# A change to a kernel

A Trainium2 kernel in raw Bass. Each change is traced through the code before it is run; then its result is given, and at the end why.

## The inputs

The reference program's inputs, by name, type and shape:

~~~text
x: float32 [3125, 256]
src: int32 [50000]
dst: int32 [50000]
L0_gnn_W1_l: float32 [256, 256]
L0_gnn_W1_r: float32 [256, 256]
L0_gnn_b1: float32 [256]
L0_gnn_W2_l: float32 [256, 256]
L0_gnn_W2_r: float32 [256, 256]
L0_gnn_b2: float32 [256]
L0_ffn_router_w: float32 [8, 256]
L0_ffn_w1: float32 [8, 256, 256]
L0_ffn_b1: float32 [8, 256]
L0_ffn_w2: float32 [8, 256, 256]
L0_ffn_b2: float32 [8, 256]
~~~

## The kernel

This version passes the check below. Parts that the changes do not touch are left out, as marked.

~~~python
from contextlib import ExitStack
import concourse.bass as bass
from concourse import mybir
F32 = mybir.dt.float32
F16 = mybir.dt.float16
I32 = mybir.dt.int32
U32 = mybir.dt.uint32
ALU = mybir.AluOpType
ACT = mybir.ActivationFunctionType
AX = mybir.AxisListType
RMAX = bass.bass_isa.ReduceOp.max
P = 128
EPS = 1e-5
EXPONENT_AT = 23
def build(nc, x, src, dst, w1l, w1r, b1, w2l, w2r, b2, router_w, ew1, eb1, ew2, eb2, out):
    N, D = x.shape
    E = src.shape[0]
    KD = D // P
    NT = -(-N // P)
    LAST = N - (NT - 1) * P
    WD = 4
    KEYS = NT * WD
    GW = 8
    HALF = 4
    TILE_GROUPS = P // (GW * WD)
    NW = -(-N // (GW * WD)) * GW
    NGROUP = NW // GW
    WPP = 112
    NG = NW // WPP
    PARTS = ((0, 4), (4, NG))
    RUN = 125
    FIRSTS = 4
    CHUNK = FIRSTS * RUN
    NCH = E // CHUNK
    ALL_COLS = 400
    ALL_ROWS = E // ALL_COLS
    AC = NT * P
    NE = router_w.shape[0]
    TOPK = 2
    BATCH = 4
    AHEAD = BATCH - 1
    NB = (NT + AHEAD) // BATCH
    RING8 = 2 * BATCH
    REGION = N + P + (-(N + P)) % 16
    MAX_TILES = (TOPK * N) // P + NE
    MIN_TILES = (TOPK * N) // P
    YS_TILES = MAX_TILES + 1
    SPARE = YS_TILES - MIN_TILES
    MIN_PAIRS = (TOPK * N) // P // 2
    NTAB = MAX_TILES + 6
# ... lines 51 to 53 left out
    with ExitStack() as ctx:
        def sb(name, shape, dt):
            return ctx.enter_context(nc.sbuf_tensor(name, shape, dt))
        def sem(name):
            return ctx.enter_context(nc.semaphore(name))
        bank = [ctx.enter_context(nc.psum_tensor(f"bank{i}", [P, 512], F32)) for i in range(4, 8)]
        counts_ps = ctx.enter_context(nc.psum_tensor("counts_ps", [P, 4, 512], F32))
        z1_dram = nc.dram_tensor("z1_dram", (NT * P, D), F32, kind="Internal").ap()
        z2_dram = nc.dram_tensor("z2_dram", (NT * P, D), F32, kind="Internal").ap()
        y2_dram = nc.dram_tensor("y2_dram", (NT * P, 2 * D), F16, kind="Internal").ap()
        u_dram = nc.dram_tensor("u_dram", (NT * P, D), F32, kind="Internal").ap()
        xs_dram = nc.dram_tensor("xs_dram", (NE * REGION, D), F32, kind="Internal").ap()
        ys_dram = nc.dram_tensor("ys_dram", ((YS_TILES + SPARE) * P, D), F32, kind="Internal").ap()
# ... lines 67 to 81 left out
        rows = sb("rows", [P, 4 * D], F32)
        xt, nrm, nrm_t, zi = (rows[:, k * D:(k + 1) * D] for k in range(4))
        zt = sb("zt", [P, D], F32)
        yo = sb("yo", [P, 2 * D], F16)
# ... lines 86 to 102 left out
        STEP = 4
        STEPS = ALL_COLS // STEP
# ... lines 105 to 109 left out
        def early(shape, dt, parts=P):
            n = 1 if dt is F16 else 2
            for d in shape:
                n *= d
            a = adj_flat[0:parts, used[0]:used[0] + n].bitcast(dt)
            used[0] += n + n % 2
            assert used[0] <= NT * AC - AC
            return a.rearrange("p (a b) -> p a b", b=shape[1]) if len(shape) == 2 else a
# ... lines 118 to 150 left out
        def later(shape, dt, flat=onehots, used=oh_used):
            n = 1
            for d in shape:
                n *= d
            a = flat[:, used[0]:used[0] + 2 * n].bitcast(dt)
            used[0] += 2 * n
            if len(shape) == 2:
                a = a.rearrange("p (a b) -> p a b", b=shape[1])
            if len(shape) == 3:
                a = a.rearrange("p (a b c) -> p a b c", b=shape[1], c=shape[2])
            return a
# ... lines 162 to 176 left out
        before = later([BATCH + 1, NE], F32)
# ... lines 178 to 189 left out
        FREE_TILES = 2 * KD * D // P
        ew1_sb, ew2_sb, eb_sb = (adj[:, n * NE:(n + 1) * NE, 0:2 * KD * D].bitcast(F32) for n in range(3))
        assert 3 * NE <= NT and KD == 2
        def ew(of, e, k):
            return of[:, bass.ds(e, 1), k * D:(k + 1) * D].rearrange("p a n -> p (a n)")
# ... lines 195 to 197 left out
        def expert(shape, dt):
            n = 2
            for d in shape:
                n *= d
            if moe_used[0] % AC == 0:
                moe_used[0] += 2 * KD * D
            if moe_used[0] // AC != (moe_used[0] + n - 1) // AC:
                moe_used[0] = (moe_used[0] // AC + 1) * AC + 2 * KD * D
            assert moe_used[0] % AC + n <= AC
            return later(shape, dt, adj_flat, moe_used)
        def expert_y(shape, dt):
            a = later(shape, dt, y_flat, y_used)
            assert y_used[0] <= NT * 2 * D
            return a
        xe = [expert([D], F32) for _ in range(2)]
        xe_t = [expert([D], F32) for _ in range(2)]
        hb = [expert([D], F32) for _ in range(2)]
        ge = [expert([D], F32) for _ in range(2)]
        ge_t = [expert([D], F32) for _ in range(2)]
        ye = [expert([D], F32) for _ in range(2)]
        zero_t = expert_y([D], F32)
        cnt = expert([NE], F32)
        end_i = expert([NE], I32)
        nt_i = expert([NE], I32)
        nt_f = expert([NE], F32)
        cum = [expert([NE], F32) for _ in range(4)]
        jump = expert([NE], F32)
        first_row = expert([NE], F32)
        iota_j = key_t[:, 0:2 * NTAB].bitcast(I32)
        jf = expert([NTAB], F32)
        tab_e = expert([NTAB], F32)
        tab_r = expert([NTAB], F32)
        past = expert([NTAB], F32)
        past_all = expert([NE - 1, NTAB], F32)
        stay_all = expert([NE - 1, NTAB], F32)
        stay = expert([NTAB], F32)
        tab_ei = expert([NTAB // 2], I32)
        tab_ef = expert([NTAB], F32)
        tab_ri = expert([NTAB], I32)
        npair_i = expert([2], I32)
        ends_i = expert([2], I32)
        slots_f = expert([NB * BATCH * TOPK], F32)
        moved = expert([NB * BATCH * TOPK], F32)
        slots_y = expert([NB * BATCH, TOPK], U32)
        place_f = [expert([NB * BATCH * TOPK], F32) for _ in range(2)]
        RING = 3
        assert (NT - 1) % RING == 0
        yg = expert_y([RING * TOPK, D], F32)
        ug = expert_y([RING, D], F32)
        og = expert_y([RING, D], F32)
        gix = expert([RING, TOPK], U32)
        names = ["edges_in", "x_in", "w_in", "consts", "iota", "first_ge", "firsts", "chunk_ix", "chunk_in", "start_ix",
                 "run_in", "keys", "keys_tr", "keys_in", "onehot", "counted", "adj_in", "wsq", "wnorm", "wsum", "wroot",
                 "scaled", "var_in", "rstd_in", "normed", "nrm_tr", "nrm_t_in", "projected", "hi_in", "yz_in", "z_out",
                 "agg", "z_in", "h_in", "y2_out", "zx_taken", "sums_free", "logits_in", "tok_free", "node_in", "pad_ok", "flag_in", "flag_all",
                 "tri_in", "rw_in", "u_ready", "u_out", "logits", "top", "expd", "masks", "prefix", "slots",
                 "flag_out", "all_in", "all_free", "all_keys", "all_onehot", "all_counted", "all_open", "all_window", "all_kept",
                 "all_done", "deg_eq", "deg_counted", "all_degrees", "held", "pool_held", "pool_step", "z1_in", "table", "ends", "padded", "ys_padded", "zeros", "ew_in", "xe_in", "xe_tr", "xe_t_in", "hid", "hb_in", "ge_in", "ge_tr",
                 "ge_t_in", "ye_ps", "ye_in", "ye_out", "gix_in", "yg_in", "ug_in", "og_in", "og_out"]
        S = {n: sem(n) for n in names}
        NQ = 5
        y2_in = [sem(f"y2_in{c}") for c in range(NQ)]
        chain = sem("dve_chain")
        chunk_in = [sem(f"chunk_in{q}") for q in range(2)]
        run_in = [sem(f"run_in{q}") for q in range(2)]
        scattered = [sem(f"scattered{q}") for q in range(2)]
        xe_in = [sem(f"xe_in{h}") for h in range(2)]
        ye_out = [sem(f"ye_out{h}") for h in range(2)]
        sum_out_of = [sem(f"sum_out{q}") for q in range(RING)]
        yg_in = [sem(f"yg_in{q}") for q in range(RING)]
        ug_in = [sem(f"ug_in{q}") for q in range(RING)]
        block = ctx.enter_context(nc.Block())
        runs_src = src[0:E].rearrange("(p c) -> p c", c=RUN)
        runs_dst = dst[0:E].rearrange("(p c) -> p c", c=RUN)
        chunks = dst.rearrange("(p c) -> p c", c=CHUNK)
        runs_of_dst = dst.rearrange("(p c) -> p c", c=RUN)
        def tile_rows(ap, t):
            return ap[bass.ds(t * P, P), :]
        def pad_experts(engine, of):
            engine.wait_ge(S["ends"], 1)
            engine.wait_ge(S["zeros"], 1)
            for e in of:
                end = engine.value_load(end_i[0:1, e:e + 1], min_val=e * REGION, max_val=e * REGION + N)
                engine.dma_start(xs_dram[bass.ds(end, P), :], zero_t).then_inc(S["padded"], 16)
        @block.sync
        def _(sp):
            sp.dma_start(dchunk, chunks).then_inc(S["edges_in"], 16)
            sp.dma_start(dnext[0:NCH - 1, 0:1], chunks[1:NCH, 0:1]).then_inc(S["edges_in"], 16)
            sp.dma_start(xt[:, :], x[0:P, :]).then_inc(S["x_in"], 16)
            for to, (l, r) in ((w, (w1l, w1r)), (w2_early, (w2l, w2r))):
                sp.dma_start(to[:, :, 0:D], l.rearrange("(k p) n -> p k n", p=P)).then_inc(S["w_in"], 16)
                sp.dma_start(to[:, :, D:2 * D], r.rearrange("(k p) n -> p k n", p=P)).then_inc(S["w_in"], 16)
            for b, v in ((b1b, b1), (b2b, b2)):
                sp.dma_start(b[:, :], v.rearrange("(a n) -> a n", a=1).to_broadcast((P, D))).then_inc(S["w_in"], 16)
            sp.wait_ge(S["normed"], 1)
            sp.dma_start(xt[:, :], x[P:2 * P, :]).then_inc(S["x_in"], 16)
            with sp.Fori(1, NT - 2) as t:
                sp.wait_ge(S["normed"], t + 1)
                sp.dma_start(xt[:, :], tile_rows(x, t + 1)).then_inc(S["x_in"], 16)
                sp.wait_ge(S["z1_in"], t)
                sp.dma_start(tile_rows(z1_dram, t - 1), zt[:, :]).then_inc(S["z_out"], 16)
            sp.wait_ge(S["pad_ok"], 1)
            sp.dma_start(xt[0:LAST, :], x[(NT - 1) * P:N, :]).then_inc(S["x_in"], 16)
            for t in range(NT - 3, NT):
                sp.wait_ge(S["z1_in"], t + 1)
                sp.dma_start(z1_dram[t * P:(t + 1) * P, :], zt[:, :]).then_inc(S["z_out"], 16)
            sp.wait_ge(S["flag_out"], 1)
            with sp.If(sp.value_load(flag_i[0:1, 0:1], min_val=0, max_val=1) == 1):
                sp.wait_ge(S["projected"], NT)
                sp.wait_ge(S["adj_in"], NGROUP)
                sp.dma_start(edge_i, dst.rearrange("(p c) -> p c", c=ALL_COLS)).then_inc(S["all_in"], 16)
                sp.wait_ge(S["all_free"], 1)
                sp.dma_start(edge_i, src.rearrange("(p c) -> p c", c=ALL_COLS)).then_inc(S["all_in"], 16)
                sp.wait_ge(S["all_done"], 1)
            sp.wait_ge(S["projected"], NT)
            sp.dma_start(w[:, :, 0:D], w2l.rearrange("(k p) n -> p k n", p=P)).then_inc(S["w_in"], 16)
            sp.dma_start(w[:, :, D:2 * D], w2r.rearrange("(k p) n -> p k n", p=P)).then_inc(S["w_in"], 16)
            sp.wait_ge(S["z_out"], 16 * NT)
            sp.dma_start(zi[:, :], z1_dram[0:P, :]).then_inc(S["z_in"], 16)
            with sp.Fori(0, NT - 1) as t:
                sp.wait_ge(S["h_in"], t + 1)
                sp.dma_start(zi[:, :], tile_rows(z1_dram, t + 1)).then_inc(S["z_in"], 16)
                sp.wait_ge(S["yz_in"], t + 1 + NT)
                sp.dma_start(tile_rows(z2_dram, t), zt[:, :]).then_inc(S["y2_out"], 16)
                sp.dma_start(tile_rows(y2_dram, t), yo[:, :]).then_inc(S["y2_out"], 16)
            sp.wait_ge(S["yz_in"], 2 * NT)
            sp.dma_start(z2_dram[(NT - 1) * P:, :], zt[:, :]).then_inc(S["y2_out"], 16)
            sp.dma_start(y2_dram[(NT - 1) * P:, :], yo[:, :]).then_inc(S["y2_out"], 16)
            sp.wait_ge(S["y2_out"], 32 * NT)
            y2v = y2_dram.rearrange("(t p) c -> p t c", p=P)
            for c in range(NQ):
                sp.dma_start(y[:, NT // NQ * c:NT // NQ * (c + 1), 0:2 * D], y2v[:, NT // NQ * c:NT // NQ * (c + 1), :]
                             ).then_inc(y2_in[c], 16)
                if c == 0:
                    sp.dma_start(zi[:, :], z2_dram[0:P, :]).then_inc(S["z_in"], 16)
                    sp.dma_start(xt[:, :], x[0:P, :]).then_inc(S["x_in"], 16)
            for k in range(KD):
                sp.dma_start(rw_t[:, k, :], router_w[:, k * P:(k + 1) * P].rearrange("e p -> p e")
                             ).then_inc(S["rw_in"], 16)
            def node_tile(t):
                sp.wait_ge(S["zx_taken"], t + 1)
                sp.dma_start(zi[:, :], tile_rows(z2_dram, t + 1)).then_inc(S["z_in"], 16)
                sp.dma_start(xt[:, :], tile_rows(x, t + 1)).then_inc(S["x_in"], 16)
                sp.wait_ge(S["u_ready"], t + 1)
                sp.dma_start(tile_rows(u_dram, t), uo).then_inc(S["u_out"], 16)
            with sp.Fori(0, FREE_TILES) as t:
                node_tile(t)
            with sp.Fori(0, NE) as e:
                node_tile(e + FREE_TILES)
                sp.wait_ge(S["agg"], NT + FREE_TILES)
                for to, w_e in ((ew1_sb, ew1), (ew2_sb, ew2)):
                    sp.dma_start(to[:, bass.ds(e, 1), :].rearrange("p a (k n) -> p (a k) n", n=D),
                                 w_e[bass.ds(e, 1), :, :].rearrange("a (k p) n -> p (a k) n", p=P)
                                 ).then_inc(S["ew_in"], 16)
                for n, b_e in enumerate((eb1, eb2)):
                    sp.dma_start(ew(eb_sb, e, n), b_e[bass.ds(e, 1), :].to_broadcast((P, D))).then_inc(S["ew_in"], 16)
            with sp.Fori(FREE_TILES + NE, NT - 2) as t:
                node_tile(t)
            sp.wait_ge(S["zx_taken"], NT - 1)
            sp.dma_start(zi[:, :], z2_dram[(NT - 1) * P:, :]).then_inc(S["z_in"], 16)
            sp.dma_start(xt[0:LAST, :], x[(NT - 1) * P:N, :]).then_inc(S["x_in"], 16)
            for t in range(NT - 2, NT):
                sp.wait_ge(S["u_ready"], t + 1)
                sp.dma_start(u_dram[t * P:(t + 1) * P, :], uo).then_inc(S["u_out"], 16)
            pad_experts(sp, range(0, NE // 2))
            sp.wait_ge(S["table"], 1)
            pairs = sp.value_load(npair_i[0:1, 0:1], min_val=MIN_PAIRS, max_val=(MAX_TILES + 1) // 2)
            def rows_of_pair(i):
                return [sp.value_load(tab_ri[0:1, bass.ds(i * 2 + h, 1)], min_val=0, max_val=NE * REGION - P)
                        for h in range(2)]
            def load_pair(i, rows_at=None):
                for h, row in enumerate(rows_at or rows_of_pair(i)):
                    sp.dma_start(xe[h], xs_dram[bass.ds(row, P), :]).then_inc(xe_in[h], 16)
            first_rows = rows_of_pair(0)
            sp.wait_ge(S["padded"], 16 * NE)
            for q in range(2):
                sp.wait_ge(scattered[q], 16 * TOPK * len(range(q, NT, 2)))
            load_pair(0, first_rows)
            end = sp.value_load(ends_i[0:1, 0:1], min_val=MIN_TILES * P, max_val=YS_TILES * P)
            sp.dma_start(ys_dram[bass.ds(end, SPARE * P), :].rearrange("(t p) n -> p t n", p=P),
                         zero_t.rearrange("p (a n) -> p a n", a=1).to_broadcast((P, SPARE, D))
                         ).then_inc(S["ys_padded"], 16)
            sp.wait_ge(S["xe_tr"], 1)
            load_pair(1)
            with sp.Fori(0, pairs) as i:
                sp.wait_ge(S["xe_tr"], i + 2)
                load_pair(i + 2)
            sp.wait_ge(S["u_out"], 16 * NT)
            for t in range(RING):
                sp.dma_start(ug[:, t, :], u_dram[t * P:(t + 1) * P, :]).then_inc(ug_in[t], 16)
            def sum_out(t, s, more=True):
                sp.wait_ge(S["og_in"], t + 1)
                sp.dma_start(tile_rows(out, t), og[:, s, :]).then_inc(sum_out_of[s], 16)
                if more:
                    sp.dma_start(ug[:, s, :], tile_rows(u_dram, t + RING)).then_inc(ug_in[s], 16)
            sum_out(0, 0)
            with sp.Fori(0, NT // RING - 1) as i:
                for q in range(RING):
                    sum_out(i * RING + (q + 1), (q + 1) % RING)
            for t in range(NT - RING, NT - 1):
                sum_out(t, t % RING, False)
            sp.wait_ge(S["og_in"], NT)
            sp.dma_start(out[(NT - 1) * P:N, :], og[0:LAST, (NT - 1) % RING, :]
                         ).then_inc(sum_out_of[(NT - 1) % RING], 16)
            for q in range(RING):
                sp.wait_ge(sum_out_of[q], 16 * len(range(q, NT, RING)))
        @block.gpsimd
        def _(pool):
            g = nc.gpsimd
            g.iota(wstart, [[WD, NW]], base=0, channel_multiplier=0).then_inc(S["iota"], 1)
            g.iota(wlo_i, [[WD * WPP, NG]], base=0, channel_multiplier=WD).then_inc(S["iota"], 1)
            g.iota(iota_4[:, :, :], [[1, P], [0, HALF]], base=1, channel_multiplier=0,
                   allow_small_or_imprecise_dtypes=True).then_inc(S["iota"], 1)
            pool.wait_ge(S["consts"], 1)
            g.affine_select(out=ident[:, :], in_=ident[:, :], compare_op=ALU.not_equal, fill=1.0, base=0,
                            pattern=[[-1, P]], channel_multiplier=1).then_inc(S["iota"], 1)
            pool.wait_ge(S["chunk_ix"], 1)
            for part, (lo, hi) in enumerate(PARTS):
                for k in range(lo, hi):
                    g.indirect_dma_start(crow[:, k, :], None, runs_of_dst,
                                         bass.IndirectOffsetOnAxis(ap=row_u[:, k:k + 1], axis=0)
                                         ).then_inc(chunk_in[part], 16)
            for part, (lo, hi) in enumerate(PARTS):
                pool.wait_ge(S["start_ix"], part + 1)
                for k in range(lo, hi):
                    for r, v in ((run_d, runs_dst), (run_s, runs_src)):
                        g.indirect_dma_start(r[:, k, :], None, v,
                                             bass.IndirectOffsetOnAxis(ap=start_u[:, k:k + 1], axis=1)
                                             ).then_inc(run_in[part], 16)
            with pool.Fori(0, NT) as t:
                pool.wait_ge(S["var_in"], t + 1)
                g.tensor_tensor(stat[:, 8:9], stat[:, 9:10], stat[:, 10:11], ALU.pow).then_inc(S["pool_step"], 1)
                pool.wait_ge(S["pool_step"], t + 1)
                g.tensor_tensor(stat[:, 13:14], stat[:, 8:9], stat[:, 12:13], ALU.mult).then_inc(S["rstd_in"], 1)
            pool.wait_ge(S["flag_in"], len(PARTS))
            g.partition_all_reduce(flag_all[:, :], flag[:, :], P, RMAX).then_inc(S["flag_all"], 1)
            pool.wait_ge(S["agg"], 1)
            g.iota(iota_ei, [[1, NE]], base=0, channel_multiplier=0).then_inc(S["iota"], 1)
            g.iota(iota_j, [[1, NTAB]], base=0, channel_multiplier=0).then_inc(S["iota"], 1)
            pool.wait_ge(S["tri_in"], 1)
            g.affine_select(out=node[:, NB * BATCH - 1:], in_=node[:, NB * BATCH - 1:], compare_op=ALU.is_ge, fill=0.0,
                            base=LAST - 1, pattern=[[0, 1]], channel_multiplier=-1).then_inc(S["iota"], 1)
            g.affine_select(out=tri, in_=tri, compare_op=ALU.is_gt, fill=0.0, base=0,
                            pattern=[[1, P]], channel_multiplier=-1).then_inc(S["iota"], 1)
            def root(t):
                pool.wait_ge(S["var_in"], t + NT + 1)
                g.tensor_tensor(stat[:, 8:9], stat[:, 9:10], stat[:, 10:11], ALU.pow).then_inc(S["rstd_in"], 1)
            def scatter(i, s, rows=P, first=False):
                pool.wait_ge(S["slots"], i * 2 + (s // BATCH + 1))
                pool.sem_inc(S["pool_held"], 1)
                for k in range(TOPK):
                    g.indirect_dma_start(xs_dram, bass.IndirectOffsetOnAxis(
                        ap=slot_u[s // BATCH][0:rows, s % BATCH * TOPK + k:s % BATCH * TOPK + k + 1], axis=0),
                        tok[(s + RING8 - AHEAD) % RING8][0:rows, :], None).then_inc(scattered[(s + 1) % 2], 16)
                if not first:
                    last = s % 2
                    pool.wait_ge(scattered[last], (i * BATCH + ((s - BATCH) // 2 + 1)) * (16 * TOPK))
                    pool.sem_inc(S["tok_free"], 1)
            def turn_of_tiles(i, first=False):
                for r in range(1, RING8 + 1):
                    root(i * RING8 + r)
                    for s in {1: (), RING8: (RING8 - 2, RING8 - 1)}.get(r, (r - 2,)):
                        if s >= AHEAD or not first:
                            scatter(i, s, first=first and s == AHEAD)
# ... lines 462 to 477 left out
            def gather(t, s):
                pool.wait_ge(S["gix_in"], t + 1)
                pool.sem_inc(S["pool_held"], 1)
                for k in range(TOPK):
                    g.indirect_dma_start(yg[:, s * TOPK + k, :], None, ys_rows,
                                         bass.IndirectOffsetOnAxis(ap=gix[:, s, k:k + 1], axis=0)
                                         ).then_inc(yg_in[s], 16)
# ... lines 485 to 488 left out
        def group_onehots(dve, group, slot):
            dve.wait_ge(S["counted"], group - 1)
            group_onehots_now(group, slot)
        def group_onehots_now(group, slot):
            for oh, n, of in ((oh_src, P, lo_t), (oh_key, KEYS, key_t)):
                last = nc.vector.tensor_tensor(
                    oh[0:RUN, slot, :].rearrange("p (g k w) -> p g k w", g=2, w=HALF),
                    iota_4[0:RUN, 0:n, :].rearrange("p (g k) w -> p g k w", g=1).to_broadcast((RUN, 2, n, HALF)),
                    of[0:RUN, bass.ds(group * GW, GW)].rearrange("p (g a w) -> p g a w", g=2, a=1
                                                                 ).to_broadcast((RUN, 2, n, HALF)), ALU.is_equal)
            last.then_inc(S["onehot"], 1)
        def group_counts(pe, group, slot):
            pe.wait_ge(S["onehot"], group + 1)
            for g in range(2):
                stat_g = oh_src[0:RUN, slot, g * HALF * P:(g + 1) * HALF * P].rearrange("p (k w) -> p k w", w=HALF)
                mov_g = oh_key[0:RUN, slot, g * HALF * KEYS:(g + 1) * HALF * KEYS].rearrange("p (k w) -> p k w", w=HALF)
                for h in range(HALF):
                    last = nc.tensor.matmul(counts_ps[:, 2 * slot + g, h * P:h * P + KEYS],
                                            stat_g[:, :, h:h + 1].rearrange("p k a -> p (k a)"),
                                            mov_g[:, :, h:h + 1].rearrange("p k a -> p (k a)"), start=True, stop=True)
            last.then_inc(S["counted"], 1)
        def group_keep(act, group, slot):
            act.wait_ge(S["counted"], group + 1)
            nc.scalar.activation(
                adj[:, :, bass.ds(group * GW * WD, GW * WD)].rearrange("p b (h d) -> p b h d", d=WD),
                counts_ps[:, 2 * slot:2 * slot + 2, :].rearrange("p g (w c) -> p (g w) c", w=HALF)[:, :, 0:KEYS]
                .rearrange("p h (b d) -> p b h d", d=WD),
                ACT.Copy).then_inc(S["adj_in"], 1)
        PER3 = 56
        @block.vector
        def _(dve):
# ... lines 520 to 522 left out
            def link(ins):
                count[0] += 1
                ins.then_inc(chain, 1)
                dve.wait_ge(chain, base[0] + count[0])
# ... lines 527 to 604 left out
            def stats(t):
                dve.wait_ge(S["x_in"], 16 * (t + 1))
                link(v.bn_stats(stat[:, 0:6], xt[:, :]))
                dve.sem_inc(S["held"], 1)
                link(v.bn_aggr(stat[:, 6:8], stat[:, 0:6]))
                v.tensor_scalar(stat[:, 12:13], stat[:, 6:7], -1.0, None, ALU.mult)
                v.tensor_scalar(stat[:, 9:10], stat[:, 7:8], EPS, None, ALU.add).then_inc(S["var_in"], 1)
            def split_y(t, out_, scale, bias=None):
                dve.wait_ge(S["hi_in"], t + 1)
                last = v.scalar_tensor_tensor(out_[0], bank[1][:, 0:D], scale, out_[1], ALU.mult, ALU.subtract)
                if bias is not None:
                    last = v.tensor_tensor(zt[:, :], bank[1][:, D:2 * D], bias, ALU.add)
                last.then_inc(S["yz_in"], 1)
            def yrow(t):
                return (y[:, bass.ds(t, 1), 0:D].rearrange("p a n -> p (a n)"),
                        y[:, bass.ds(t, 1), D:2 * D].rearrange("p a n -> p (a n)"))
# ... lines 621 to 624 left out
            def phase1(t, first=False, groups=TILE_GROUPS):
                stats(t)
                for q in range(groups):
                    group = t * TILE_GROUPS + q
                    if first and q < 2:
                        group_onehots_now(group, q % 2)
                    else:
                        group_onehots(dve, group, q % 2)
                    if q == min(2, groups - 1) and not first:
                        split_y(t - 1, yrow(t - 1), s1)
# ... lines 635 to 646 left out
            dve.wait_ge(S["nrm_tr"], NT - 1)
            link(v.memset(xt[:, :], 0.0))
            v.memset(stat[:, 11:12], 0.0).then_inc(S["pad_ok"], 1)
            phase1(NT - 1, groups=NGROUP - (NT - 1) * TILE_GROUPS)
# ... lines 651 to 657 left out
                def then(ins, at=0):
                    n[0] += 1
                    ins.then_inc(S["all_keys"], 1)
                    dve.wait_ge(S["all_keys"], at + n[0])
# ... lines 662 to 688 left out
                                col = (i * 2 + q) * STEP + c
                                v.tensor_scalar(all_src[:, q, c, :], all_iota,
                                                edge_lo[:, bass.ds(col, 1)], None, ALU.is_equal)
                                last = v.tensor_scalar(all_key[:, q, c, :], all_iota[:, 0:KEYS],
                                                       edge_key[:, bass.ds(col, 1)], None, ALU.is_equal)
                            last.then_inc(S["all_onehot"], 1)
                dve.wait_ge(S["all_degrees"], NT)
            dve.wait_ge(S["deg_counted"], 1)
            link(v.tensor_scalar(rdeg1[:, :], bank[2][:, 0:NT], 1.0, None, ALU.max))
            link(v.reciprocal(rdeg[:, :], rdeg1[:, :]))
            link(v.tensor_scalar(rdeg1[:, :], rdeg[:, :], i1, None, ALU.mult))
            def phase2(t, s):
                dve.wait_ge(S["z_in"], 16 * (t + 1))
                link(v.tensor_tensor(zi[:, :], zi[:, :], b1b[:, :], ALU.add))
                dve.wait_ge(S["agg"], t + 1)
                d = rdeg1[:, bass.ds(t, 1)]
                link(v.scalar_tensor_tensor(zi[:, :], counts_ps[:, s, 0:D], d, zi[:, :], ALU.mult, ALU.add))
                dve.wait_ge(S["nrm_tr"], t + NT)
                v.scalar_tensor_tensor(nrm[:, :], counts_ps[:, s, D:2 * D], d, zi[:, :], ALU.mult, ALU.add
                                       ).then_inc(S["h_in"], 1)
            def phase2_split(t, first=False):
                if first:
                    dve.wait_ge(S["z_out"], 16 * NT)
                else:
                    dve.wait_ge(S["y2_out"], 32 * t)
                split_y(t + NT, (yo[:, 0:D], yo[:, D:2 * D]), s2, b2b[:, :])
            phase2(0, 0)
            phase2(1, 1)
            phase2_split(0, True)
            phase2(2, 0)
            phase2_split(1)
            per = 4
            with dve.Fori(1, NT // 2) as i:
                start = count[0]
                base[0] = (i - 1) * per
                for q in range(2):
                    phase2(i * 2 + (q + 1), (q + 1) % 2)
                    phase2_split(i * 2 + q)
                assert count[0] - start == per
            base[0] = 0
            count[0] += per * (NT // 2 - 2)
            phase2_split(NT - 1)
            dve.wait_ge(S["counted"], NGROUP)
            dve.wait_ge(S["projected"], 2 * NT)
            v.memset(node[:, 0:AHEAD], 0.0)
            link(v.memset(node[:, AHEAD:], 1.0))
            v.memset(before[:, 0:1, :], 0.0)
            v.memset(tri, 1.0).then_inc(S["tri_in"], 1)
            dve.wait_ge(S["iota"], 8)
            link(v.tensor_copy(iota_e, iota_ei))
            link(v.tensor_scalar(base_e, iota_e, float(REGION), None, ALU.mult))
            link(v.tensor_scalar(rdeg[:, :], rdeg[:, :], i2, None, ALU.mult))
            dve.sem_inc(S["sums_free"], 1)
            def x2_and_norm(t, s, k, alone=False):
                dve.wait_ge(S["z_in"], 16 * (t + 1 + NT))
                dve.wait_ge(S["x_in"], 16 * (t + 1 + NT))
                if not alone:
                    dve.wait_ge(S["u_ready"], t)
                v.tensor_tensor(zt[:, :], zi[:, :], xt[:, :], ALU.add).then_inc(S["zx_taken"], 1)
                dve.wait_ge(S["zx_taken"], t + 1)
                dve.wait_ge(S["agg"], t + 1 + NT)
                d = rdeg[:, bass.ds(t, 1)]
                link(v.scalar_tensor_tensor(zt[:, :], counts_ps[:, s, 0:D], d, zt[:, :], ALU.mult, ALU.add))
                v.scalar_tensor_tensor(zt[:, :], counts_ps[:, s, D:2 * D], d, zt[:, :], ALU.mult, ALU.add
                                       ).then_inc(S["sums_free"], 1)
                dve.wait_ge(S["sums_free"], t + 2)
                link(v.bn_stats(stat[:, 0:6], zt[:, :]))
                dve.sem_inc(S["held"], 1)
                link(v.bn_aggr(stat[:, 6:8], stat[:, 0:6]))
                v.tensor_scalar(stat[:, 9:10], stat[:, 7:8], EPS, None, ALU.add).then_inc(S["var_in"], 1)
                dve.wait_ge(S["tok_free"], t + 1)
                dve.wait_ge(S["rstd_in"], t + 1 + NT)
                v.tensor_scalar(tok[k], zt[:, :], stat[:, 6:7], stat[:, 8:9], ALU.subtract, ALU.mult
                                ).then_inc(S["normed"], 1)
                dve.wait_ge(S["normed"], t + 1 + NT)
                if not alone:
                    dve.wait_ge(S["u_out"], t * 16)
                v.tensor_tensor(uo, zt[:, :], tok[k], ALU.add).then_inc(S["u_ready"], 1)
            def each(a, n):
                return a.rearrange("p (t a) -> p t a", a=1).to_broadcast((P, a.shape[1], n))
            def choose(j):
                dve.wait_ge(S["logits"], j * BATCH + 1)
                v.tensor_copy(lg, bank[1][:, 0:BATCH * NE].rearrange("p (t e) -> p t e", e=NE)
                              ).then_inc(S["logits_in"], 1)
                dve.wait_ge(S["logits_in"], j + 1)
                dve.sem_inc(S["held"], 1)
                for q in range(BATCH):
                    last = v.max(mx[:, q, :], lg[:, q, :])
                link(last)
                v.tensor_tensor(less, mx, mx[:, :, 0:1].to_broadcast((P, BATCH, NE)), ALU.subtract
                                ).then_inc(S["top"], 1)
                for q in range(BATCH):
                    last = v.max_index(mix[:, q, :], mx[:, q, :], lg[:, q, :])
                link(last)
                link(v.tensor_copy(pick, mix[:, :, 0:TOPK]))
                link(v.tensor_tensor(mask, iota_e.rearrange("p (a e) -> p a e", a=1).to_broadcast((P, BATCH * TOPK, NE)),
                                     each(pick.rearrange("p t k -> p (t k)"), NE), ALU.is_equal))
                by_rank = mask.rearrange("p (t k) e -> p t k e", k=TOPK)
                link(v.tensor_tensor(both, by_rank[:, :, 0, :], by_rank[:, :, 1, :], ALU.add))
                link(v.tensor_tensor(both, both, each(node[:, bass.ds(j * BATCH, BATCH)], NE), ALU.mult))
                v.tensor_copy(pairs_of[:, 0:1, :], both[:, 0:1, :])
                link(v.tensor_tensor(pairs_of[:, 1:, :], both[:, 1:, :], both[:, 0:BATCH - 1, :], ALU.add))
                v.tensor_copy(before[:, 1:3, :], pairs_of[:, 0:2, :])
                v.tensor_tensor(before[:, 3:5, :], pairs_of[:, 2:4, :], pairs_of[:, 0:2, :], ALU.add
                                ).then_inc(S["masks"], 1)
                dve.wait_ge(S["expd"], j + 1)
                link(v.tensor_reduce(esum, ex, AX.X, ALU.add))
                link(v.reciprocal(resum, esum))
                link(v.tensor_tensor(prob, ex[:, :, 0:TOPK], each(resum, TOPK), ALU.mult))
                link(v.tensor_reduce(esum, prob, AX.X, ALU.add))
                link(v.tensor_scalar(esum, esum, 1e-12, None, ALU.max))
                link(v.reciprocal(resum, esum))
                v.tensor_tensor(coef[:, bass.ds(j * BATCH, BATCH), :], prob, each(resum, TOPK), ALU.mult)
            def place(j, s):
                dve.wait_ge(S["prefix"], j + 1)
                link(v.tensor_tensor(pos, bank[3][:, 0:BATCH * NE].rearrange("p (t e) -> p t e", e=NE),
                                     base_e.rearrange("p (a e) -> p a e", a=1).to_broadcast((P, BATCH, NE)), ALU.add))
                v.tensor_tensor(base_e, base_e, bank[3][:, BATCH * NE:(BATCH + 1) * NE], ALU.add)
                for k in range(TOPK):
                    last = v.tensor_tensor(posm.rearrange("p (t k) e -> p t k e", k=TOPK)[:, :, k, :],
                                           mask.rearrange("p (t k) e -> p t k e", k=TOPK)[:, :, k, :], pos, ALU.mult)
                link(last)
                link(v.tensor_reduce(slot_f, posm, AX.X, ALU.add))
                v.tensor_copy(slots[:, bass.ds(j * BATCH * TOPK, BATCH * TOPK)], slot_f)
                v.tensor_copy(slot_u[s], slot_f).then_inc(S["slots"], 1)
            x2_and_norm(0, 0, 0, True)
            with dve.Fori(0, (NT - 1) // RING8) as i:
                start = count[0]
                base[0] = i * PER3
                for r in range(1, RING8 + 1):
                    x2_and_norm(i * RING8 + r, r % 2, r % RING8)
                    for half in range(2):
                        if r == half * BATCH + 1:
                            choose(i * 2 + half)
                        if r == half * BATCH + 2:
                            place(i * 2 + half, half)
                assert count[0] - start == PER3, count[0] - start
            base[0] = 0
            count[0] += PER3 * ((NT - 1) // RING8 - 1)
            choose(NB - 1)
            place(NB - 1, 0)
            dve.wait_ge(S["agg"], 2 * NT)
            v.memset(zero_t, 0.0).then_inc(S["zeros"], 1)
            v.tensor_copy(end_i, base_e).then_inc(S["ends"], 1)
            link(v.scalar_tensor_tensor(cnt, iota_e, -float(REGION), base_e, ALU.mult, ALU.add))
            link(v.tensor_scalar(nt_i, cnt, float(P - 1), None, ALU.add))
            link(v.tensor_scalar(nt_i, nt_i, P.bit_length() - 1, None, ALU.logical_shift_right))
            link(v.tensor_copy(cum[0], nt_i))
            for n, d in enumerate((1, 2, 4)):
                v.tensor_copy(cum[n + 1][:, 0:d], cum[n][:, 0:d])
                link(v.tensor_tensor(cum[n + 1][:, d:NE], cum[n][:, d:NE], cum[n][:, 0:NE - d], ALU.add))
            total = cum[3][:, NE - 1:NE]
            link(v.tensor_scalar(first_row[:, 1:NE], cum[3][:, 0:NE - 1], -float(P), None, ALU.mult))
            link(v.memset(first_row[:, 0:1], 0.0))
            link(v.scalar_tensor_tensor(first_row, iota_e, float(REGION), first_row, ALU.mult, ALU.add))
            link(v.tensor_tensor(jump[:, 0:NE - 1], first_row[:, 1:NE], first_row[:, 0:NE - 1], ALU.subtract))
            link(v.tensor_copy(jf, iota_j))
            shape = (P, NE - 1, NTAB)
            link(v.tensor_tensor(past_all, jf.rearrange("p (a j) -> p a j", a=1).to_broadcast(shape),
                                 cum[3][:, 0:NE - 1].rearrange("p (e a) -> p e a", a=1).to_broadcast(shape), ALU.is_ge))
            v.tensor_reduce(tab_e, past_all.rearrange("p e j -> p j e"), AX.X, ALU.add)
            link(v.tensor_tensor(stay_all, past_all,
                                 jump[:, 0:NE - 1].rearrange("p (e a) -> p e a", a=1).to_broadcast(shape), ALU.mult))
            link(v.tensor_reduce(stay, stay_all.rearrange("p e j -> p j e"), AX.X, ALU.add))
            link(v.scalar_tensor_tensor(tab_r, jf, float(P), stay, ALU.mult, ALU.add))
            link(v.tensor_scalar(stay, jf, total, None, ALU.is_lt))
            v.tensor_scalar(past, jf, total, None, ALU.is_ge)
            link(v.tensor_copy(cnt[:, 0:1], tab_e[:, 0:1]))
            link(v.tensor_copy(cnt[:, 1:2], tab_r[:, 0:1]))
            v.tensor_tensor(tab_e, tab_e, stay, ALU.mult)
            link(v.tensor_tensor(tab_r, tab_r, stay, ALU.mult))
            link(v.scalar_tensor_tensor(tab_ef, past, cnt[:, 0:1], tab_e, ALU.mult, ALU.add))
            of_pair = tab_ef.rearrange("p (i h) -> p i h", h=2)
            v.scalar_tensor_tensor(tab_ei, of_pair[:, :, 1:2].rearrange("p i h -> p (i h)"), float(NE),
                                   of_pair[:, :, 0:1].rearrange("p i h -> p (i h)"), ALU.mult, ALU.add)
            link(v.scalar_tensor_tensor(tab_ri, past, cnt[:, 1:2], tab_r, ALU.mult, ALU.add))
            v.tensor_scalar(ends_i[:, 0:1], total, float(P), None, ALU.mult)
            link(v.tensor_scalar(npair_i[:, 1:2], total, 1.0, None, ALU.add))
            v.tensor_scalar(npair_i[:, 0:1], npair_i[:, 1:2], 1, None, ALU.logical_shift_right).then_inc(S["table"], 1)
            link(v.tensor_copy(slots_f, slots))
            for e in range(1, NE):
                link(v.tensor_scalar(moved, slots_f, float(e * REGION), jump[:, e - 1:e], ALU.is_ge, ALU.mult))
                if e == 1:
                    kept = slots_f
                link(v.tensor_tensor(place_f[e % 2], kept, moved, ALU.subtract))
                kept = place_f[e % 2]
            v.tensor_copy(slots_y.rearrange("p t k -> p (t k)"), kept)
            dve.wait_ge(S["ew_in"], 16 * 4 * NE)
            dve.wait_ge(S["table"], 1)
            pairs = dve.value_load(npair_i[0:1, 0:1], min_val=MIN_PAIRS, max_val=(MAX_TILES + 1) // 2)
            def experts_of(i):
                both_of = dve.value_load(tab_ei[0:1, bass.ds(i, 1)], min_val=0, max_val=NE * NE - 1)
                return both_of % NE, both_of // NE
            def hidden(i, es):
                for h in range(2):
                    dve.wait_ge(S["hid"], i * 2 + h + 1)
                    v.tensor_tensor(hb[h], counts_ps[:, 2 + h, 0:D], ew(eb_sb, es[h], 0), ALU.add
                                    ).then_inc(S["hb_in"], 1)
            def result(i, es, first=False):
                for h in range(2):
                    dve.wait_ge(S["ye_ps"], i * 2 + h + 1)
                    if not first:
                        dve.wait_ge(ye_out[h], i * 16)
                    v.tensor_tensor(ye[h], bank[2 + h][:, 0:D], ew(eb_sb, es[h], 1), ALU.add).then_inc(S["ye_in"], 1)
            dve.sem_inc(S["ye_in"], 2)
            hidden(0, experts_of(0))
            hidden(1, experts_of(1))
            result(0, experts_of(0), True)
            with dve.Fori(1, pairs) as i:
                hidden(i + 1, experts_of(i + 1))
                result(i, experts_of(i))
            def indices(t, s):
                link(v.tensor_copy(gix[:, s, :], slots_y[:, bass.ds(t + AHEAD, 1), :].rearrange("p a k -> p (a k)")))
                v.memset(stat[:, 14:15], 0.0).then_inc(S["gix_in"], 1)
            def combine(t, s, turn, more=True, first=False):
                dve.wait_ge(yg_in[s], turn * (16 * TOPK) + 16 * TOPK)
                dve.wait_ge(ug_in[s], turn * 16 + 16)
                if not first:
                    dve.wait_ge(sum_out_of[s], turn * 16)
                for k in range(TOPK):
                    ins = v.scalar_tensor_tensor(og[:, s, :], yg[:, s * TOPK + k, :],
                                                 coef[:, bass.ds(t + AHEAD, 1), k:k + 1].rearrange("p a k -> p (a k)"),
                                                 ug[:, s, :] if k == 0 else og[:, s, :], ALU.mult, ALU.add)
                    if k == 0:
                        link(ins)
                ins.then_inc(S["og_in"], 1)
                if more:
                    indices(t + RING, s)
            for t in range(RING):
                indices(t, t)
            for t in range(RING):
                combine(t, t, 0, True, True)
            combine(RING, 0, 1)
            with dve.Fori(1, NT // RING - 1) as i:
                start = count[0]
                base[0] = (i - 1) * (2 * RING)
                for q in range(RING):
                    combine(i * RING + (q + 1), (q + 1) % RING, i + (q + 1) // RING)
                assert count[0] - start == 2 * RING
            base[0] = 0
            count[0] += 2 * RING * (NT // RING - 3)
            for t in range(NT - RING, NT):
                combine(t, t % RING, t // RING, False)
        @block.tensor
        def _(pe):
            te = nc.tensor
            pe.wait_ge(S["consts"], 2)
            pe.wait_ge(S["first_ge"], 1)
            for k in range(NG):
                for j in range(FIRSTS):
                    last = te.matmul(bank[2][0:WPP, k:k + 1], below[:, j, k * WPP:(k + 1) * WPP], one_h[0:NCH, :],
# ... lines 940 to 961 left out
            def transposes(t):
                for k in range(KD):
                    last = te.transpose(bank[0][:, k * P:(k + 1) * P], nrm[:, k * P:(k + 1) * P], ident[:, :])
                last.then_inc(S["nrm_tr"], 1)
            def project_half(t, k, first=False, layer1=False):
                if k == 0:
                    pe.wait_ge(S["nrm_t_in"], t + 1)
                    if not first:
                        pe.wait_ge(S["yz_in"], t)
                        if layer1:
                            pe.wait_ge(S["z1_in"], t)
                last = te.matmul(bank[1][:, :], nrm_t[:, k * P:(k + 1) * P], w[:, k, :],
                                 start=(k == 0), stop=(k == KD - 1))
                if k == KD - 1:
                    last.then_inc(S["projected"], 1)
            def project(t, layer1=False):
                for k in range(KD):
                    project_half(t, k, False, layer1)
            def counts(group, slot, fresh):
                if fresh:
                    pe.wait_ge(S["scaled"], 1)
                else:
                    pe.wait_ge(S["adj_in"], group - 1)
                group_counts(pe, group, slot)
            def phase1(t, first=False, groups=TILE_GROUPS):
                for q in range(groups):
                    counts(t * TILE_GROUPS + q, q % 2, first and q < 2)
                    if q == 1:
                        pe.wait_ge(S["normed"], t + 1)
                        if not first:
                            pe.wait_ge(S["nrm_t_in"], t)
                        transposes(t)
                    if q >= 2:
                        project_half(t, q - 2, first, True)
                if groups == 2:
                    project(t, True)
# ... lines 998 to 1001 left out
            def aggregate(t, s, mid=None, at=NT // 3, mid2=None, ready=None):
                for b in range(NT):
                    if ready is not None:
                        ready(b)
                    if mid is not None and b == at:
                        mid()
                    if mid2 is not None and b == NT - 2:
                        mid2()
                    last = te.matmul(counts_ps[:, s, :], adj[:, b, bass.ds(t * P, P)], y[:, b, :],
                                     start=(b == 0), stop=(b == NT - 1))
                last.then_inc(S["agg"], 1)
            def phase2(t, s, fresh=False, first=False):
                if not fresh:
                    pe.wait_ge(S["h_in"], t - 1)
                def mid():
                    pe.wait_ge(S["h_in"], t)
                    pe.wait_ge(S["nrm_t_in"], t + NT - 1)
                    transposes(t + NT - 1)
                aggregate(t, s, None if first else mid)
                if not first:
                    project(t + NT - 1)
# ... lines 1023 to 1052 left out
            with pe.Fori(1, NT // 2) as i:
                for q in range(2):
                    phase2(i * 2 + (q + 1), (q + 1) % 2)
            pe.wait_ge(S["h_in"], NT)
            pe.wait_ge(S["nrm_t_in"], 2 * NT - 1)
            transposes(2 * NT - 1)
# ... lines 1059 to 1075 left out
            def prefix(j):
                pe.wait_ge(S["masks"], j + 1)
                te.matmul(bank[3][:, 0:BATCH * NE], tri, both.rearrange("p t e -> p (t e)"), start=True, stop=False)
                te.matmul(bank[3][:, 0:BATCH * NE], ones[:, :], before[:, 0:BATCH, :].rearrange("p t e -> p (t e)"),
                          start=False, stop=True)
                te.matmul(bank[3][:, BATCH * NE:(BATCH + 1) * NE], ones[:, :],
                          before[:, BATCH:, :].rearrange("p t e -> p (t e)"), start=True, stop=True
                          ).then_inc(S["prefix"], 1)
            def first_reads(b):
                if b % (NT // NQ) == 0:
                    pe.wait_ge(y2_in[b // (NT // NQ)], 16)
            aggregate(0, 0, ready=first_reads)
            pe.wait_ge(S["rw_in"], 16 * KD)
# ... lines 1089 to 1101 left out
            def turn_rows(i):
                for h in range(2):
                    pe.wait_ge(xe_in[h], i * 16 + 16)
                    for k in range(KD):
                        last = te.transpose(counts_ps[:, h, k * P:(k + 1) * P], xe[h][:, k * P:(k + 1) * P], ident[:, :])
                last.then_inc(S["xe_tr"], 1)
# ... lines 1108 to 1111 left out
            def experts_of(i):
                both_of = pe.value_load(tab_ei[0:1, bass.ds(i, 1)], min_val=0, max_val=NE * NE - 1)
                return both_of % NE, both_of // NE
            def hidden(i, es):
                for h in range(2):
                    pe.wait_ge(S["xe_t_in"], i * 2 + h + 1)
                    for k in range(KD):
                        last = te.matmul(counts_ps[:, 2 + h, 0:D], xe_t[h][:, k * P:(k + 1) * P], ew(ew1_sb, es[h], k),
                                         start=(k == 0), stop=(k == KD - 1))
                    last.then_inc(S["hid"], 1)
            def turn_hidden(i):
                for h in range(2):
                    pe.wait_ge(S["ge_in"], i * 2 + h + 1)
                    for k in range(KD):
                        last = te.transpose(bank[h][:, k * P:(k + 1) * P], ge[h][:, k * P:(k + 1) * P], ident[:, :])
                    last.then_inc(S["ge_tr"], 1)
            def result(i, es):
                for h in range(2):
                    pe.wait_ge(S["ge_t_in"], i * 2 + h + 1)
                    pe.wait_ge(S["ye_in"], i * 2 + h + 1)
                    for k in range(KD):
                        last = te.matmul(bank[2 + h][:, 0:D], ge_t[h][:, k * P:(k + 1) * P], ew(ew2_sb, es[h], k),
                                         start=(k == 0), stop=(k == KD - 1))
                    last.then_inc(S["ye_ps"], 1)
# ... lines 1136 to 1146 left out
        def _(act):
# ... lines 1148 to 1152 left out
            def turn(t, func):
                act.wait_ge(S["nrm_tr"], t + 1)
                act.wait_ge(S["projected"], t)
                a.activation(nrm_t[:, :], bank[0][:, 0:D], func).then_inc(S["nrm_t_in"], 1)
            def high(t, to, scale):
                act.wait_ge(S["projected"], t + 1)
                a.activation(to, bank[1][:, 0:D], ACT.Copy, scale=scale).then_inc(S["hi_in"], 1)
            def phase1(t, first=False, groups=TILE_GROUPS):
                for q in range(groups):
                    if q == 0:
                        act.wait_ge(S["rstd_in"], t + 1)
                        if not first:
                            act.wait_ge(S["nrm_tr"], t)
                        a.activation(nrm[:, :], xt[:, :], ACT.Identity, bias=stat[:, 13:14], scale=stat[:, 8:9]
                                     ).then_inc(S["normed"], 1)
                    group_keep(act, t * TILE_GROUPS + q, q % 2)
# ... lines 1169 to 1195 left out
            def phase2(t, first=False):
                turn(t + NT, ACT.Relu)
                if not first:
                    act.wait_ge(S["y2_out"], 32 * t)
                high(t + NT, yo[:, D:2 * D], scl_i[:, 9:10].bitcast(F32))
            phase2(0, True)
            with act.Fori(1, NT) as t:
                phase2(t)
            def phase3(t):
                act.wait_ge(S["nrm_tr"], t + 1 + 2 * NT)
                a.activation(nrm_t[:, :], bank[0][:, 0:D], ACT.Copy).then_inc(S["nrm_t_in"], 1)
            def powers(j):
                act.wait_ge(S["top"], j + 1)
                a.activation(ex, less, ACT.Exp).then_inc(S["expd"], 1)
# ... lines 1210 to 1220 left out
            def turn_rows():
                for h in range(2):
                    a.activation(xe_t[h], counts_ps[:, h, 0:D], ACT.Copy).then_inc(S["xe_t_in"], 1)
            a.activation(scl[:, 14:15], scl[:, 8:9], ACT.Gelu)
            def gelu(i):
                for h in range(2):
                    act.wait_ge(S["hb_in"], i * 2 + h + 1)
                    a.activation(ge[h], hb[h], ACT.Gelu).then_inc(S["ge_in"], 1)
# ... lines 1229 to 1240 left out
_INS = ["x", "src", "dst", "L0_gnn_W1_l", "L0_gnn_W1_r", "L0_gnn_b1", "L0_gnn_W2_l", "L0_gnn_W2_r", "L0_gnn_b2",
        "L0_ffn_router_w", "L0_ffn_w1", "L0_ffn_b1", "L0_ffn_w2", "L0_ffn_b2"]
def kernel(**inputs):
# ... lines 1244 to 1249 left out
    for name in _INS:
        a = _np.ascontiguousarray(inputs[name])
        arrays[f"in_{name}"] = a
        args.append(nc.dram_tensor(f"in_{name}", a.shape, _mybir.dt.from_np(a.dtype), kind="ExternalInput").ap())
    out = nc.dram_tensor("out_0", arrays["in_x"].shape, F32, kind="ExternalOutput").ap()
# ... lines 1255 to 1259 left out
~~~

## The check

Each version is built for the chip and then run in the instruction-level simulator with its race detector on. The run must end, and the outputs must be finite and agree with the reference within bounds. A version can fail by a data race, a semaphore race, a deadlock, NaN or inf, wrong values, a read of memory that it has not written, or a refusal by the build. The simulator fills memory that was never written with NaN and refuses most reads of bytes that still belong to an earlier tile.

## Change 1, to the kernel above

~~~diff
--- before.py
+++ after.py
@@ -320,17 +320,22 @@
                 sp.wait_ge(S["yz_in"], t + 1 + NT)
                 sp.dma_start(tile_rows(z2_dram, t), zt[:, :]).then_inc(S["y2_out"], 16)
                 sp.dma_start(tile_rows(y2_dram, t), yo[:, :]).then_inc(S["y2_out"], 16)
+            y2v = y2_dram.rearrange("(t p) c -> p t c", p=P)
+            def y2_chunk(c):
+                sp.dma_start(y[:, NT // NQ * c:NT // NQ * (c + 1), 0:2 * D], y2v[:, NT // NQ * c:NT // NQ * (c + 1), :]
+                             ).then_inc(y2_in[c], 16)
+            sp.wait_ge(S["y2_out"], 32 * (NT - 1))
+            sp.wait_ge(S["agg"], NT)
+            for c in range(NQ - 1):
+                y2_chunk(c)
+            sp.wait_ge(S["h_in"], NT)
+            sp.dma_start(zi[:, :], z2_dram[0:P, :]).then_inc(S["z_in"], 16)
+            sp.dma_start(xt[:, :], x[0:P, :]).then_inc(S["x_in"], 16)
             sp.wait_ge(S["yz_in"], 2 * NT)
             sp.dma_start(z2_dram[(NT - 1) * P:, :], zt[:, :]).then_inc(S["y2_out"], 16)
             sp.dma_start(y2_dram[(NT - 1) * P:, :], yo[:, :]).then_inc(S["y2_out"], 16)
             sp.wait_ge(S["y2_out"], 32 * NT)
-            y2v = y2_dram.rearrange("(t p) c -> p t c", p=P)
-            for c in range(NQ):
-                sp.dma_start(y[:, NT // NQ * c:NT // NQ * (c + 1), 0:2 * D], y2v[:, NT // NQ * c:NT // NQ * (c + 1), :]
-                             ).then_inc(y2_in[c], 16)
-                if c == 0:
-                    sp.dma_start(zi[:, :], z2_dram[0:P, :]).then_inc(S["z_in"], 16)
-                    sp.dma_start(xt[:, :], x[0:P, :]).then_inc(S["x_in"], 16)
+            y2_chunk(NQ - 1)
             for k in range(KD):
                 sp.dma_start(rw_t[:, k, :], router_w[:, k * P:(k + 1) * P].rearrange("e p -> p e")
                              ).then_inc(S["rw_in"], 16)
~~~

### Trace

1. The diff has one SP region.
   - Hunk part a: `y2v` moves up, and the chunk load becomes `y2_chunk(c)`, touching `y`, `y2_dram` and `y2_in[c]`.
   - Part b: new waits on `y2_out` at 32*(NT-1) and on `agg` at NT, then chunks 0 to 3.
   - Part c: a new wait on `h_in` at NT, then the loads of `zi` from `z2_dram` and of `xt` from `x`, with increments of `z_in` and `x_in`.
   - Part d: the stores of the last tile from `zt` and `yo` keep their waits and now follow those loads. After `y2_out` reaches 32*NT only chunk 4 is issued. The old loop over NQ is gone.

2. Sizes. `(NT - 1) % RING == 0`, the turns of 8 tiles, and NT//NQ chunks fit NT = 25. Then NW = 784 is a multiple of 112, NG = 7, and NGROUP = 98. These numbers are used below. The slices of `y2_chunk` are 5 tiles each, as before, and every operand keeps its shape, so the new calls add no illegal operand.

3. Is `y2_dram` written before chunks 0 to 3 read it? The loop `with sp.Fori(0, NT - 1) as t` issues two DMAs on `y2_out` per trip: trip 0 tile 0, trip 12 tile 12, trip 23 tile 23. That is 48 DMAs, 768 counts in all. The wait is for 32*24 = 768, and no other `y2_out` increment is issued before it. So the count means all 48 completed, each with its full 16. Chunks 0 to 3 read tiles 0 to 19, and `z2_dram[0:P, :]` is tile 0. All have landed. The Trainium skill page on DMA warns that two transfers in flight on one semaphore can fill each other's count, but waiting for the entire issued total leaves no room for that.

4. Does chunk 0 overwrite `y` while layer 1 still reads it? `aggregate` reads `y[:, b, :]` and increments `agg` with its last matmul. Layer 1 gives 25 increments. The 26th needs `aggregate(0, 0, ready=first_reads)`, whose b = 0 waits for `y2_in[0]`, so `agg >= 25` can be met only by the layer 1 products. TensorE matmuls complete in program order, so the read side is closed by `sp.wait_ge(S["agg"], NT)`.

5. Is `zi` free? The DVE's `phase2(24)` waits `z_in` 400, adds `b1b` into `zi`, and reads `zi` last in the operation that increments `h_in`. `sp.wait_ge(S["h_in"], NT)` closes this. The new load makes `z_in` reach 416. The layer 1 waits top out at 400 and have passed by then, so the extra count meets none of them wrongly.

6. Is `xt` free? Layer 1 reads it in `stats` and in the ACT normalisation that increments `normed`. The last projection of layer 1 and everything in `phase2` follow those. `phase2` on DVE, ACT and PE uses `zi`, `nrm`, `nrm_t` and the banks, with no `xt` in the printed lines. `x_in` goes from 400 to 416, and its first reader is `x2_and_norm(0, ...)`, which waits for 16*26 = 416. Closed.

7. Can the new waits deadlock? `h_in` 25 needs `phase2(24)`: its `zi` load is issued in trip 23, its `agg` 25 comes from PE, which waits for `h_in` 23 and 24. In the DVE loop, i = 11 runs `phase2(23)`, `phase2_split(22)`, `phase2(24)`, `phase2_split(23)`. SP's trip 23 already waits for `yz_in` 49, which comes from `phase2_split(23)`, after `phase2(24)`. So `h_in` 25 and `agg` 25 are already reached on leaving the loop. Of the counts that SP's DMAs raise, `phase2_split(24)` waits for `y2_out` 768 only, and ACT before its last `high` likewise. No cycle.

8. Could PE now start layer 2 too early? Chunk 0 may land before `yz_in` 50. PE reaches the aggregate after `pe.wait_ge(S["h_in"], NT)` and `transposes(2 * NT - 1)`. `counts_ps` slot 0 was last read by `phase2(24)`, covered by `h_in` 25. The lines 1059 to 1075 that follow are left out.

9. Which orderings did the old position of the `zi` and `xt` loads provide? They came after `sp.wait_ge(S["y2_out"], 32 * NT)`, meaning the last store from `zt` had completed. The DVE used `z_in` 416 and `x_in` 416 as its permission to go on. The first write that follows is, in `x2_and_norm(0, 0, 0, True)`:
   `v.tensor_tensor(zt[:, :], zi[:, :], xt[:, :], ALU.add).then_inc(S["zx_taken"], 1)`.
   It overwrites `zt`, which `sp.dma_start(z2_dram[(NT - 1) * P:, :], zt[:, :])` reads. Now both counts can reach 416 before that store is even issued.

10. Does another wait order the two? DVE after `phase2_split(24)`: `counted` 98, `projected` 50, memsets with `tri_in`, `iota` 8, three linked operations, `sums_free`, then `z_in` 416 and `x_in` 416. `alone=True` skips `u_ready`. The wait `agg` 26 stands after the write.
    - `projected` 50 comes from PE and precedes the last split.
    - `iota` 8 comes from Pool: three iotas and `ident`, then `iota_ei`, `iota_j`, and the `affine_select` operations on `node` and `tri`. Pool waits there for `agg` 1 and `tri_in` 1, nothing from the SP store.
    - `z_in` and `x_in` come from DMAs issued before the store. Their completion says nothing of a later DMA.
    - `y2_out` was last waited for by DVE at 768, which excludes the last pair.
    So the store's read of `zt` has only `yz_in` 50 before it and no path to the DVE write.

11. Is `yo` exposed as well? After the last split the DVE writes `yo` again, through its view `uo`, only behind its wait for `agg` 26, which needs the last chunk. The last chunk waits for `y2_out` 800, so its tiles 20 to 24 are in DRAM. `node_tile` loads `z2_dram` tile 24 much later on SP, past the same wait. Those are sound.

12. How soon could it matter? The DVE does a few small operations and the Pool selects before the write, while the store carries roughly the 2 µs fixed cost that the Trainium skill's DMA page gives. The values stored may survive on a given schedule, yet no semaphore enforces it. If the write wins, `z2_dram` tile 24 holds layer 2 sums of tile 0.

13. Weighing: chunks, `zi`, `xt` and the counts are ordered, and no hang follows. The unordered pair is the DMA read of `zt` for the last z2 tile against the DVE write of `zt` in `x2_and_norm(0)`. A race detector should meet it before any wrong value is compared, so the forecast is a data race.

Verdict before the run: it fails with a data race (chance of passing: 7 in 100).

### Result

The version failed with a data race.

~~~text
RaceCondition: Single-core race (core 0)
WRITE(zt) without proper synchronization with prior op READ(zt) that updates y2_out to 784, but this WRITE only waited on y2_out >= 768. The prior op is SDMA packets on HWDGE queue of SP (qSPDynamicHW) engines 0,1,2,3,4,5,6,7,8,9,10,11,12,13,14,15 (#139 on engine 0).
Prior Instruction I-165 :  SP DMACopy wait:S[yz_in]>=50 out=[dt.float32@z2_dram_set+786432:[[256, 128], [1, 256]]] in=[dt.float32@zt_set:[[256, 128], [1, 256]]] queue=qSPDynamicHW mode=Copy oob_is_err=True cce_op=AluOpType.bypass single_packet=False ant_dge_precooked=True  update:S[y2_out]+=16
Current Instruction I-1632 : DVE TensorTensor wait:S[x_in]>=416 out=[dt.float32@zt_set:[[256, 128], [1, 256]]] in=[dt.float32@rows_set+768:[[1024, 128], [1, 256]], dt.float32@rows_set:[[1024, 128], [1, 256]]] op=AluOpType.add  update:S[zx_taken]++1
~~~

## Trying a fix

Steps 9 and 10 found this: I-165 reads `zt` and brings `y2_out` to 784, while DVE's I-1632 writes `zt` knowing only 768. DVE needs a wait of its own; one before `x2_and_norm(0, 0, 0, True)` supplies it and leaves the early loads alone.

~~~diff
--- before.py
+++ after.py
@@ -817,4 +817,5 @@
                 v.tensor_copy(slots[:, bass.ds(j * BATCH * TOPK, BATCH * TOPK)], slot_f)
                 v.tensor_copy(slot_u[s], slot_f).then_inc(S["slots"], 1)
+            dve.wait_ge(S["y2_out"], 32 * NT)
             x2_and_norm(0, 0, 0, True)
             with dve.Fori(0, (NT - 1) // RING8) as i:
~~~

At 800 every `y2_out` transfer has completed, so the reads of `zt` and `yo` both precede the write. SP issues the last pair after `yz_in` 50, which DVE increments earlier, so no cycle arises, and no later increment of `y2_out` is printed. The remaining risk is a second race hidden in left-out PE or ACT lines that relied on chunk 0 following the last store. The printed waits make that unlikely. Chance of passing: 88 in 100.

The patched version passed the check.

The run confirms that the added wait removes the reported race and that nothing else fails the check; the patched version was not run on a chip. It cures the fault. It also holds the first `zt` write until the last store from `yo` has completed, which that write does not need; overlap with the store from `zt` was the fault itself. Moving the `zi` and `xt` loads back below SP's wait for the full count would also mend it, at the price of that part of the change.

## Why change 1 failed

The deciding rule, from the Trainium skill's DMA page, is that a DMA's full completion count is what shows it has finished; the completion of a load issued earlier says nothing of a DMA issued after it. Before the change both loads stood below `sp.wait_ge(S["y2_out"], 32 * NT)`, so their counts also vouched for the store. A chip has no other guard here, so it could store wrong rows in the last tile of `z2_dram`.

The trace in hindsight. The forecast was right, by the real cause: steps 9 and 10 found the pair and the missing wait, and the message confirms both.

Step 11 is false in "`node_tile` loads `z2_dram` tile 24": its last call is t = 22 and loads tile 23; tile 24 has its own `sp.dma_start(zi[:, :], z2_dram[(NT - 1) * P:, :])`.

Step 12 is false in "holds layer 2 sums of tile 0": the aggregate needs `y2_in[4]`, issued after `y2_out` 800, so only `zi` + `xt` of tile 0 could be stored.

Step 8 leaned on left-out lines; the patched version's pass shows no fault there. The runs do not show which values a chip would store.

To carry over. When loads are hoisted above a completion wait, list each consumer that used those loads' semaphores as its only proof that an earlier store had finished reading its source buffer. Check that the buffer's next writer is still ordered after the store's full count, by a wait of its own or through another engine that waited for it.
